# A change to a kernel

A Trainium2 kernel in raw Bass. Each change is traced through the code before it is run; then its result is given, and at the end why.

## The kernel

This version passes the check below. Parts that the changes do not touch are left out, as marked.

~~~python
from contextlib import ExitStack
import concourse.bass as bass
from concourse import mybir
F32 = mybir.dt.float32
F32R = mybir.dt.float32r
I32 = mybir.dt.int32
ALU = mybir.AluOpType
ACT = mybir.ActivationFunctionType
AX_X = mybir.AxisListType.X
P = 128
def gnn_moe(nc, x, src, dst, edge_attr, W1f, b1f, W2f, b2f, W1m, b1m, W2m, b2m,
            g_int, beta_int, g_bn, beta_bn, Wg, bg, bias, W1, b1, W2, b2, out):
    N, F = x.shape
    E = edge_attr.shape[0]
    NE, _, H = W1.shape
    TP = 125
    ROWS = ((0, TP // 16 * 16), (TP // 16 * 16, TP))
    NT = N // TP
    T = 4
    TE = P
# ... lines 21 to 25 left out
    KF = F // P
    KH = H // P
    F2 = 2 * F
    C = F2 // P
    EPS = 1e-5
    assert N == NT * TP and 0 < LAST <= 32 and NG % 4 == 0 and F == KF * P and F2 <= 512
    NPAD = N + N % 2
    HALF = [(0, 314), (314, NPAD)]
    PASSES = ((0, 0), (0, 1), (1, 0))
# ... lines 35 to 43 left out
    def spread(v, n):
        return v.rearrange("(a f) -> a f", a=1).broadcast_to((TP, n))
    whole = ExitStack()
    with whole:
        def sb(stack, name, shape, dt=F32, side="left"):
            return stack.enter_context(nc.sbuf_tensor(name, shape, dt, side=side))
        def ps(stack, name, shape, dt=F32):
            return stack.enter_context(nc.psum_tensor(name, shape, dt))
        def sems(stack, *names):
            return [stack.enter_context(nc.semaphore(n)) for n in names]
        x_sb = sb(whole, "x_sb", [TP, NT, F])
        xln = sb(whole, "xln", [TP, NT, F])
        ident = sb(whole, "ident", [P, P])
        ln_stats = sb(whole, "ln_stats", [TP, NT, 6])
# ... lines 58 to 64 stand in the diff
        ea_in = sems(whole, "ea_in0", "ea_in1")
        idx_in, idx_ok = sems(whole, "idx_in", "idx_ok")
        got_dst = sems(whole, *(f"got_dst{b}" for b in range(4)))
        got_src = sems(whole, *(f"got_src{b}" for b in range(4)))
        idx_num = sb(whole, "idx_num", [TE, NG, 2 * T])
        warm = sb(whole, "warm", [TP, 1])
        hv_hi, hv_lo = sems(whole, "hv_hi", "hv_lo")
        zg_stored = sems(whole, "zg_stored0", "zg_stored1")
        hv_stored = sems(whole, "hv_stored0", "hv_stored1")
# ... lines 74 to 76 left out
        hvT_hl = [[sb(msg_mem, f"hvT{b}_{n}", [P, KF, G], F32R, side="right") for n in ("hi", "lo")]
# ... lines 78 to 89 left out
        def load_ea(sp, g, b, short=False):
# ... lines 91 to 99 left out
        with ExitStack() as s:
# ... lines 101 to 113 left out
            (x_in, b_in, w_in2, zeroed, ident_ok, dve_done, std_ok, xln_ok, xT_psum, xT_hi, xT_lo, wab_hi,
             wab_lo0, wab_lo, row_psum, dst_ok, src_ok, ids_clear, ids_float, ids_psum, ids_spread) = sems(
# ... lines 116 to 118 left out
            wab_in = sems(s, "wdst_in", "wsrc_in")
            with nc.Block(no_gpsimd_drain=True) as block:
                @block.sync
                def _(sp):
                    for lo, up in ROWS:
                        sp.dma_start(x_sb[lo:up], x_v[lo:up]).then_inc(x_in, 16)
# ... lines 125 to 132 left out
                    for b, v in enumerate((b1f, b1m)):
                        sp.dma_start(b1_bc[:, b * F:(b + 1) * F], spread(v, F)).then_inc(b_in, 16)
                    load_ea(sp, 0, 0)
                    for b, w in enumerate((W1f, W1m)):
                        sp.dma_start(w1raw[:, :, b * F:(b + 1) * F],
                                     w[2 * F:3 * F, :].rearrange("(k p) n -> p k n", p=P)).then_inc(w_in2, 16)
                    for b, w in enumerate((W2f, W2m)):
                        sp.dma_start(w2raw[:, b * KF:(b + 1) * KF, :],
                                     w.rearrange("(k p) n -> p k n", p=P)).then_inc(w_in2, 16)
                    for t in range(NT):
                        sp.wait_ge(dst_ok, t + 1)
                        for lo, up in ROWS:
                            sp.dma_start(table_dst[t * TP + lo:t * TP + up, :],
                                         rows[0][lo:up, t, :]).then_inc(dst_stored, 16)
                    load_ea(sp, 1, 1)
                    for t in range(NT):
                        sp.wait_ge(src_ok, t + 1)
# ... lines 150 to 156 stand in the diff
                    nc.gpsimd.memset(row_int[:], -1).then_inc(ids_clear, 1)
                    nc.gpsimd.memset(warm[:], 1.0)
                    nc.gpsimd.memset(idx_num[:, NF, :], 0.0).then_inc(zeroed, 1)
                    nc.gpsimd.memset(ident[:], 0.0).then_inc(zeroed, 1)
                    pool.wait_ge(zeroed, 2)
                    nc.gpsimd.affine_select(out=ident[:], in_=ident[:], compare_op=ALU.not_equal, fill=1.0,
                                            base=0, pattern=[[-1, P]], channel_multiplier=1).then_inc(ident_ok, 1)
# ... lines 164 to 174 left out
                def _(dve):
                    dve.wait_ge(x_in, 32)
                    for t in range(NT):
                        nc.vector.bn_stats(ln_stats[:, t, :], x_sb[:, t, :]).then_inc(dve_done, 1)
                    for t in range(NT):
                        dve.wait_ge(dve_done, t + 1)
                        nc.vector.bn_aggr(ln_mv[:, t, :], ln_stats[:, t, :]).then_inc(dve_done, 1)
                    dve.wait_ge(dve_done, 2 * NT)
                    nc.vector.tensor_scalar(ln_std[:], ln_mv[:, :, 1], EPS, None, ALU.add).then_inc(dve_done, 1)
                    dve.wait_ge(std_ok, 1)
                    nc.vector.reciprocal(ln_std[:], ln_std[:]).then_inc(dve_done, 1)
                    dve.wait_ge(dve_done, 2 * NT + 2)
                    def normalize(t):
                        nc.vector.tensor_scalar(xln[:, t, :], x_sb[:, t, :], ln_mv[:, t, 0:1], ln_std[:, t:t + 1],
                                                ALU.subtract, ALU.mult).then_inc(xln_ok, 1)
                    def x_lo(t):
                        dve.wait_ge(xT_hi, t + 1)
                        nc.vector.tensor_tensor(xT_hl[1][:, :, t * TP:(t + 1) * TP], p_xT[t % 4],
                                                xT_hl[0][:, :, t * TP:(t + 1) * TP], ALU.subtract).then_inc(xT_lo, 1)
                    def dst_weights_lo(k):
                        dve.wait_ge(wab_hi, 1)
                        nc.vector.tensor_tensor(w1ab_hl[1][:, 0, k], w1ab[:, 0, k], w1ab_hl[0][:, 0, k],
                                                ALU.subtract).then_inc(wab_lo0, 1)
                    def add_bias(t):
                        dve.wait_ge(row_psum, t + 1)
                        nc.vector.tensor_tensor(rows[0][:, t, :], p_row[t % 4], b1_bc[:], ALU.add).then_inc(dst_ok, 1)
# ... lines 201 to 213 left out
                    nc.vector.tensor_tensor(w1ab_hl[1][:, 1], w1ab[:, 1], w1ab_hl[0][:, 1],
                                            ALU.subtract).then_inc(wab_lo, 1)
# ... lines 216 to 533 left out
                    groups(pe, step)
        edge_mem.close()
        agg = sb(whole, "agg", [TP, NT, F])
        raw1 = [sb(whole, f"raw1_{b}", [P, KF, H]) for b in range(2)]
# ... lines 538 to 543 stand in the diff
            sp.dma_start(raw1[b][:], W1[e].rearrange("(k p) n -> p k n", p=P)).then_inc(raw_in[b], 16)
            sp.dma_start(raw2[b][:], W2[e].rearrange("(k p) n -> p k n", p=P)).then_inc(raw_in[b], 16)
        with ExitStack() as s:
            mv = sb(s, "mv", [P, KF, 2])
            tmp = sb(s, "tmp", [P, 4, KF])
            msgT = sb(s, "msgT", [P, KF, G])
            msg = sb(s, "msg", [TE, 2, T, F], F32R)
            onehot = [sb(s, f"onehot{b}", [TE, T, N], F32R) for b in range(2)]
            node_id = sb(s, "node_id", [TE, N])
# ... lines 553 to 557 left out
            (chain, std2_ok, bn_ok, zero_ok, gate_ok, v_psum, msgT_ok, msg_psum,
             msg_hi, msg_lo, onehot_free, summed, agg_ok) = sems(
                s, "chain", "std2_ok", "bn_ok", "zero_ok", "gate_ok", "v_psum", "msgT_ok",
                "msg_psum", "msg_hi", "msg_lo", "onehot_free", "summed", "agg_ok")
            with nc.Block(no_gpsimd_drain=True) as block:
                @block.sync
                def _(sp):
# ... lines 565 to 567 left out
                    with sp.Fori(1, NQUAD) as i:
                        for b in range(4):
                            g = 4 * i + b
                            sp.wait_ge(hv_lo, g - 3)
                            load_hidden(sp, g, b)
                            sp.wait_ge(msgT_ok, KF * (g - 3))
# ... lines 574 to 579 stand in the diff
                                   allow_small_or_imprecise_dtypes=True).then_inc(ids_ok, 1)
                    def step(i, b, first=False, last=False):
                        if not (last and b >= 2):
                            split_hidden(pool, 4 * i + b + 2, (b + 2) % 4)
                        if last and b >= 2:
                            e = b - 2
                            pool.wait_ge(w1e_hi, e + 1)
                            nc.gpsimd.tensor_tensor(w1e[e][1][:], raw1[e][:], w1e[e][0][:],
                                                    ALU.subtract).then_inc(w1e_lo, 1)
                            pool.wait_ge(w2e_hi, e + 1)
                            nc.gpsimd.tensor_tensor(w2e[e][1][:], raw2[e][:], w2e[e][0][:],
                                                    ALU.subtract).then_inc(w2e_lo, 1)
                    groups(pool, step)
                @block.scalar
                def _(act):
                    def sigmoid(i, b):
                        act.wait_ge(gate_in[b], 16 * i + 16)
                        for j in range(KF):
                            nc.scalar.activation(gate[b][:, j, :], gate[b][:, j, :], ACT.Sigmoid,
                                                 bias=tmp[:, 3, j:j + 1],
                                                 scale=tmp[:, 1, j:j + 1]).then_inc(gate_ok, 1)
                    def step(i, b, first=False, last=False):
# ... lines 602 to 612 left out
                        if last:
                            act.wait_ge(raw_in[b // 2], 32)
                            if b % 2 == 0:
                                nc.scalar.copy(w1e[b // 2][0][:], raw1[b // 2][:]).then_inc(w1e_hi, 1)
                            else:
                                nc.scalar.copy(w2e[b // 2][0][:], raw2[b // 2][:]).then_inc(w2e_hi, 1)
                    nc.scalar.activation(warm[:], warm[:], ACT.Sqrt)
                    act.wait_ge(chain, 2)
                    nc.scalar.activation(tmp[:, 0, :], tmp[:, 0, :], ACT.Sqrt).then_inc(std2_ok, 1)
                    act.wait_ge(bn_ok, 1)
                    sigmoid(0, 0)
                    groups(act, step)
                    act.wait_ge(summed, 1)
# ... lines 626 to 632 stand in the diff
                    dve.wait_ge(chain, 1)
                    nc.vector.tensor_scalar(tmp[:, 0, :], mv[:, :, 1], EPS, None, ALU.add).then_inc(chain, 1)
                    nc.vector.tensor_tensor(tmp[:, 2, :], mv[:, :, 0], vecs[:, 2, :], ALU.add).then_inc(chain, 1)
                    dve.wait_ge(chain, 3)
                    nc.vector.tensor_tensor(tmp[:, 2, :], vecs[:, 2, :], tmp[:, 2, :],
                                            ALU.subtract).then_inc(chain, 1)
                    dve.wait_ge(std2_ok, 1)
                    nc.vector.reciprocal(tmp[:, 1, :], tmp[:, 0, :]).then_inc(chain, 1)
                    dve.wait_ge(chain, 5)
                    nc.vector.tensor_tensor(tmp[:, 1, :], tmp[:, 1, :], vecs[:, 0, :], ALU.mult).then_inc(chain, 1)
                    dve.wait_ge(chain, 6)
                    nc.vector.tensor_tensor(tmp[:, 3, :], tmp[:, 2, :], tmp[:, 1, :], ALU.mult).then_inc(chain, 1)
                    dve.wait_ge(chain, 7)
                    nc.vector.tensor_tensor(tmp[:, 3, :], tmp[:, 3, :], vecs[:, 1, :], ALU.add).then_inc(bn_ok, 1)
# ... lines 647 to 650 left out
                    def message(j, g, b, w=G):
                        dve.wait_ge(v_psum, KF * g + j + 1)
                        dve.wait_ge(gate_ok, KF * g + j + 1)
                        nc.vector.scalar_tensor_tensor(out=msgT[:, j, 0:w], in0=p_v[j][:, 0:w],
                                                       scalar=vecs[:, 3, j:j + 1], in1=gate[b][:, j, 0:w],
                                                       op0=ALU.add, op1=ALU.mult).then_inc(msgT_ok, 1)
# ... lines 657 to 665 left out
                    def step(i, b, first=False, last=False):
                        g = 4 * i + b
                        rows, nt = (LAST, 1) if last and b == 3 else (TE, T)
                        for j in range(KF):
                            dve.wait_ge(msg_hi, KF * g + j + 1)
                            nc.vector.tensor_tensor(msg[0:rows, 1, 0:nt, j * P:(j + 1) * P], p_msg[j][0:rows, 0:nt],
                                                    msg[0:rows, 0, 0:nt, j * P:(j + 1) * P],
                                                    ALU.subtract).then_inc(msg_lo, 1)
# ... lines 674 to 689 left out
                    nc.vector.tensor_copy(agg[:, 2:4, :], p_agg[1][:]).then_inc(agg_ok, 1)
                    nc.vector.tensor_copy(agg[:, 4, :], p_agg[2][:, 0, :]).then_inc(agg_ok, 1)
                @block.tensor
                def _(pe):
# ... lines 694 to 704 left out
                    def step(i, b, first=False, last=False):
                        g = 4 * i + b
                        for j in range(KF):
                            pe.wait_ge(msgT_ok, KF * g + j + 1)
                            for t, n in tiles(last and b == 3):
                                done = nc.tensor.transpose(p_msg[j][0:n, t, :], msgT[:, j, t * TE:t * TE + n],
                                                           ident[:])
                            done.then_inc(msg_psum, 1)
# ... lines 713 to 725 left out
                    for bank in p_agg:
                        nc.tensor.matmul(bank[:], zeros_r[:, 0:TP], zeros_r[:], start=True, stop=False)
                    pe.wait_ge(active_in, 16)
                    groups(pe, step)
                    for bank in p_agg:
                        last = nc.tensor.matmul(bank[:], zeros_r[:, 0:TP], zeros_r[:], start=False, stop=True)
                    last.then_inc(summed, 1)
        msg_mem.close()
        with ExitStack() as s:
            NH = 2 * KH
            ND = 3
            acc = sb(s, "acc", [TP, NT, F])
            weight = sb(s, "weight", [TP, NT, NE])
# ... lines 739 to 753 stand in the diff
            wT = sb(s, "wT", [NE, NT, TP])
            b1e = [sb(s, f"b1e{b}", [P, KH]) for b in range(2)]
            hid = [sb(s, f"hid{b}", [P, 314]) for b in range(4)]
            hT_hl = [[sb(s, f"hT{b}_{n}", [P, KH, NPAD], F32R) for n in ("hi", "lo")] for b in range(2)]
            p_h = [ps(s, f"p_h{b}", [P, 512]) for b in range(4)]
            p_y01 = [ps(s, f"p_y{b}", [P, 512]) for b in range(2)]
# ... lines 760 to 795 stand in the diff
                            sp.wait_ge(w1e_lo, e - 1)
                            sp.dma_start(raw1[b][:], W1[e].rearrange("(k p) n -> p k n", p=P)).then_inc(
                                raw_in[b], 16)
# ... lines 799 to 801 left out
                    for t in range(NT):
                        sp.wait_ge(y_added, NT * NE - NT + t + 1)
                        for lo, up in ROWS:
                            sp.dma_start(out_v[lo:up, t, :], acc[lo:up, t, :]).then_inc(out_in, 16)
# ... lines 806 to 826 stand in the diff
                        nc.gpsimd.tensor_tensor(xnT[:, :, cols], xnT_hl[0][:, :, cols], xnT_hl[1][:, :, cols],
                                                ALU.add).then_inc(xnT_ok, 1)
# ... lines 829 to 864 stand in the diff
                        act.wait_ge(h_psum, NH * (e - 1))
                        nc.scalar.copy(w1e[b][0][:], raw1[b][:]).then_inc(w1e_hi, 1)
                        nc.scalar.copy(b1e[b][:], b1T[:, bass.ds(e * KH, KH)]).then_inc(bias_ok, 1)
                    def split2(i, b):
                        act.wait_ge(y_psum, NT * (2 * i + b - 1))
                        nc.scalar.copy(w2e[b][0][:], raw2[b][:]).then_inc(w2e_hi, 1)
                    hidden(0, 0, first=True, start=True)
                    nc.scalar.activation(warm[:], warm[:], ACT.Exp)
                    hidden(0, 1, pieces=range(2), first=True)
                    act.wait_ge(log_ok, 1)
                    nc.scalar.activation(expd, diff, ACT.Exp).then_inc(exp_ok, 1)
                    hidden(0, 1, pieces=range(2, KH), first=True)
# ... lines 877 to 890 left out
                def _(dve):
                    done = [0]
                    def then(ins):
# ... lines 894 to 957 stand in the diff
                                                ALU.subtract).then_inc(w1e_lo, 1)
                    def split2(i, b):
                        dve.wait_ge(w2e_hi, 2 * i + b + 1)
                        nc.vector.tensor_tensor(w2e[b][1][:], raw2[b][:], w2e[b][0][:],
                                                ALU.subtract).then_inc(w2e_lo, 1)
                    def add(i, b, tiles=range(NT), first=False):
                        e = 2 * i + b
                        for t in tiles:
                            dve.wait_ge(y_psum, NT * e + t + 1)
                            if not first:
                                dve.wait_ge(y_added, NT * e - NT + t + 1)
                            nc.vector.scalar_tensor_tensor(out=acc[:, t, :], in0=p_y[(b + t) % 2],
                                                           scalar=weight[:, t, bass.ds(e, 1)],
                                                           in1=x_sb[:, t, :] if first else acc[:, t, :],
                                                           op0=ALU.mult, op1=ALU.add).then_inc(y_added, 1)
                    def pick(table, top, number, chosen):
                        then(nc.vector.tensor_reduce(top, table, AX_X, ALU.max))
                        then(nc.vector.tensor_tensor(pen, table, over_experts(top), ALU.is_lt))
                        then(nc.vector.scalar_tensor_tensor(out=pen, in0=pen, scalar=float(NE), in1=expert_id[:],
                                                            op0=ALU.mult, op1=ALU.add))
# ... lines 978 to 986 stand in the diff
                    then(nc.vector.scalar_tensor_tensor(out=rest, in0=pick1, scalar=-3.0e38, in1=logit,
                                                        op0=ALU.mult, op1=ALU.add))
                    pick(rest, top2, id2, pick2)
                    nc.vector.tensor_tensor(diff, top2, top1, ALU.subtract).then_inc(log_ok, 1)
                    hidden_lo(0, 1, range(KH - 1))
                    dve.wait_ge(exp_ok, 1)
                    then(nc.vector.tensor_scalar(w1st, expd, 1.0, None, ALU.add))
                    then(nc.vector.reciprocal(w1st, w1st))
                    then(nc.vector.tensor_tensor(w2nd, expd, w1st, ALU.mult))
                    then(nc.vector.tensor_tensor(pick1, pick1, over_experts(w1st), ALU.mult))
                    then(nc.vector.tensor_tensor(pick2, pick2, over_experts(w2nd), ALU.mult))
                    nc.vector.tensor_tensor(weight[:], pick1, pick2, ALU.add).then_inc(weight_ok, 1)
                    hidden_lo(0, 1, range(KH - 1, KH))
                    dve.wait_ge(weight_ok, 1)
# ... lines 1001 to 1003 left out
                    dve.wait_ge(wT_psum, 1)
                    nc.vector.tensor_copy(wT[:, 0:4, :], p_a[0:NE, 0:4 * TP].rearrange(
                        "e (t n) -> e t n", t=4)).then_inc(wT_ok, 1)
                    nc.vector.tensor_copy(wT[:, 4, :], p_b[0:NE, 0:TP]).then_inc(wT_ok, 1)
# ... lines 1008 to 1023 left out
                    hidden_lo(NE // 2 - 1, 1)
                    add(NE // 2 - 1, 0, early)
                    split2(NE // 2 - 1, 1)
                    add(NE // 2 - 1, 0, late)
                    before = NT * (NE - 1)
                    for t in range(NT):
                        dve.wait_ge(b2_psum, 1 + (t + 1) // 5)
                        dve.wait_ge(y_added, before)
                        bank = b2_bank[t // 2][0:TP, (t % 2) * F:(t % 2 + 1) * F]
                        nc.vector.tensor_tensor(acc[:, t, :], bank, acc[:, t, :], ALU.add).then_inc(b2_ok, 1)
                    dve.wait_ge(b2_ok, NT)
# ... lines 1035 to 1051 stand in the diff
                            last = nc.tensor.transpose(p_xnT[t][:, k, :], xln[:, t, k * P:(k + 1) * P],
                                                       ident[0:TP, 0:TP])
                        last.then_inc(xnT_psum, 1)
# ... lines 1055 to 1073 stand in the diff
                        pe.wait_ge(h_split, NH * e + NH)
                        for t in range(NT):
                            if not (first and t < 2):
                                pe.wait_ge(y_added, NT * e + t - 1)
                            q = 0
                            for k in range(KH):
                                for wp, dp in PASSES:
                                    last = nc.tensor.matmul(p_y[(b + t) % 2],
                                                            hT_hl[b][dp][:, k, t * TP:(t + 1) * TP],
                                                            w2e[b][wp][:, k, :], start=q == 0,
# ... lines 1084 to 1091 stand in the diff
                        for k in range(KF):
                            last = nc.tensor.matmul(p_log[:, t, :], xnT[:, k, t * TP:(t + 1) * TP], wg_sb[:, k, :],
                                                    start=k == 0, stop=k == KF - 1)
                    last.then_inc(log_psum, 1)
                    first_product(0, 1)
                    second_product(0, 0, first=True)
                    pe.wait_ge(weight_ok, 1)
                    pe.wait_ge(b1T_ok, 1)
                    for t in range(NT):
                        to = p_a[0:NE, t * TP:(t + 1) * TP] if t < 4 else p_b[0:NE, 0:TP]
                        last = nc.tensor.transpose(to, weight[:, t, :], ident[0:TP, 0:TP])
                    last.then_inc(wT_psum, 1)
# ... lines 1104 to 1108 left out
                    pe.wait_ge(wT_ok, 2)
                    for t in range(NT):
                        if t == 4:
                            pe.wait_ge(h_split, NH * NE)
                        bank = b2_bank[t // 2][0:TP, (t % 2) * F:(t % 2 + 1) * F]
# ... lines 1114 to 1136 left out
~~~

## The check

Each version is built for the chip and then run in the instruction-level simulator with its race detector on. The run must end, and the outputs must be finite and agree with the reference within bounds. A version can fail by a data race, a semaphore race, a deadlock, NaN or inf, wrong values, a read of memory that it has not written, or a refusal by the build. The simulator fills memory that was never written with NaN and refuses most reads of bytes that still belong to an earlier tile.

## Change 1, to the kernel above

~~~diff
--- before.py
+++ after.py
@@ -58,7 +58,7 @@
         ln_mv = sb(whole, "ln_mv", [TP, NT, 2])
         ln_std = sb(whole, "ln_std", [TP, NT])
         gate_stats = sb(whole, "gate_stats", [P, KF, NG * 6])
-        vecs = sb(whole, "vecs", [P, 4, KF])
+        vecs = sb(whole, "vecs", [P, 6, KF])
         dst_stored, src_stored, v_in, w1_split, w2_split = sems(
             whole, "dst_stored", "src_stored", "v_in", "w1_split", "w2_split")
         w2v_hl = [sb(whole, f"w2v_{n}", [P, KF, F], F32R) for n in ("hi", "lo")]
@@ -150,7 +150,7 @@
                         for lo, up in ROWS:
                             sp.dma_start(table_src[t * TP + lo:t * TP + up, :],
                                          rows[1][lo:up, t, :]).then_inc(src_stored, 16)
-                    for n, v in enumerate((g_int, beta_int, b2f, b2m)):
+                    for n, v in enumerate((g_int, beta_int, b2f, b2m, g_bn, beta_bn)):
                         sp.dma_start(vecs[:, n, :], column(v), allow_slow_non_contiguous=True).then_inc(v_in, 16)
                 @block.gpsimd
                 def _(pool):
@@ -538,6 +538,11 @@
         raw2 = [sb(whole, f"raw2_{b}", [P, KH, F]) for b in range(2)]
         w1e = [[sb(whole, f"w1e{b}_{n}", [P, KF, H], F32R) for n in ("hi", "lo")] for b in range(2)]
         w2e = [[sb(whole, f"w2e{b}_{n}", [P, KH, F], F32R) for n in ("hi", "lo")] for b in range(2)]
+        gate_b = sb(whole, "gate_b", [TP, 2, NE])
+        wg_sb = sb(whole, "wg_sb", [P, KF, NE])
+        b1_sb = sb(whole, "b1_sb", [NE * KH, P])
+        b2_sb = sb(whole, "b2_sb", [NE, F])
+        (n_in,) = sems(whole, "n_in")
         raw_in = sems(whole, "raw_in0", "raw_in1")
         w1e_hi, w1e_lo, w2e_hi, w2e_lo = sems(whole, "w1e_hi", "w1e_lo", "w2e_hi", "w2e_lo")
         def load_expert(sp, e, b):
@@ -574,6 +579,11 @@
                             load_gates(sp, g, b)
                     for b in range(2):
                         load_expert(sp, b, b)
+                    for n, v in enumerate((bg, bias)):
+                        sp.dma_start(gate_b[:, n, :], spread(v, NE)).then_inc(n_in, 16)
+                    sp.dma_start(wg_sb[:], Wg.rearrange("(k p) e -> p k e", p=P)).then_inc(n_in, 16)
+                    sp.dma_start(b1_sb[:], b1.rearrange("e (m p) -> (e m) p", p=P)).then_inc(n_in, 16)
+                    sp.dma_start(b2_sb[:], b2).then_inc(n_in, 16)
                 @block.gpsimd
                 def _(pool):
                     nc.gpsimd.iota(node_id[:], pattern=[[1, N]], base=0, channel_multiplier=0,
@@ -626,7 +636,7 @@
                     nc.scalar.copy(agg[:, 0:2, :], p_agg[0][:]).then_inc(agg_ok, 1)
                 @block.vector
                 def _(dve):
-                    dve.wait_ge(v_in, 64)
+                    dve.wait_ge(v_in, 96)
                     for j in range(KF):
                         last = nc.vector.bn_aggr(mv[:, j, :], gate_stats[:, j, :])
                     last.then_inc(chain, 1)
@@ -739,15 +749,11 @@
             xnT = sb(s, "xnT", [P, KF, NPAD])
             xnT_hl = [sb(s, f"xnT_{n}", [P, KF, NPAD], F32R) for n in ("hi", "lo")]
             b1T = sb(s, "b1T", [P, NE * KH])
-            ones = sb(s, "ones", [TP, TP])
-            bn_rows = sb(s, "bn_rows", [TP, 2, F])
-            gate_b = sb(s, "gate_b", [TP, 2, NE])
             dev = sb(s, "dev", [TP, NT, F])
-            sq = sb(s, "sq", [TP, NT, F])
-            rs = sb(s, "rs", [TP, F])
-            wg_sb = sb(s, "wg_sb", [P, KF, NE])
-            b1_sb = sb(s, "b1_sb", [NE * KH, P])
-            b2_sb = sb(s, "b2_sb", [NE, F])
+            st_rows = sb(s, "st_rows", [TP, 2, F])
+            bn_st = sb(s, "bn_st", [P, KF, 12])
+            bn_mv = sb(s, "bn_mv", [P, KF, 2])
+            bn_col = sb(s, "bn_col", [P, 5, KF])
             expert_id = sb(s, "expert_id", [TP, NT, NE])
             rt = sb(s, "rt", [TP, 5, NT, NE])
             rs1 = sb(s, "rs1", [TP, 8, NT])
@@ -760,36 +766,36 @@
             p_y = [bank[0:TP, 0:F] for bank in p_y01]
             p_a = ps(s, "p_a", [P, 512])
             p_b = ps(s, "p_b", [P, 512])
-            p_sum, p_var = p_h[0][0:TP, 0:F], p_h[1][0:TP, 0:F]
+            p_aggT = [[p_h[k][:, 0:4 * TP], p_h[2][:, k * TP:(k + 1) * TP]] for k in range(KF)]
+            p_scale, p_shift, p_st = p_h[3][0:TP, 0:F], p_b[0:TP, 0:F], p_a[0:TP, 0:2 * F]
             p_xnT = [bank[:, 0:KF * TP].rearrange("p (k n) -> p k n", k=KF)
-                     for bank in (p_h[2], p_h[3], p_y01[0], p_y01[1], p_b)]
+                     for bank in (p_h[0], p_h[1], p_h[2], p_b, p_y01[0])]
+            p_b1T = p_y01[1][:, 0:NE * KH]
             b2_bank = (p_a, p_b, p_h[0])
             p_log = p_b[0:TP, 0:NT * NE].rearrange("p (t e) -> p t e", t=NT)
-            (n_in, ids2_ok, ones_ok, chain2, pre_add, dev_ok, sum_psum, sq_ok, var_psum, std3_ok, std4_ok,
-             x1_ok, xn_ok, xnT_psum, xnT_hi, xnT_lo, log_psum, log_ok, exp_ok, weight_ok, wT_psum, wT_ok,
+            (ids2_ok, chain2, aggT_psum, bn_done, var_ok, std3_ok, scale_ok, shift_ok, st_psum, st_copied,
+             scaled, shifted, pool_norm, joined, eps_ok, std4_ok, x1_ok, ln_done, xn_ok, xnT_psum, xnT_hi, xnT_lo, log_psum, log_ok, exp_ok, weight_ok, wT_psum, wT_ok,
              b1_psum, b1T_ok, b2_psum, b2_ok, pad_ok, h_psum, hid_ok, h_split, y_psum, y_added, out_in,
-             bias_ok, xnT_ok, rs_ok, norm_ok) = sems(
-                s, "n_in", "ids2_ok", "ones_ok", "chain2", "pre_add", "dev_ok", "sum_psum", "sq_ok", "var_psum",
-                "std3_ok", "std4_ok", "x1_ok", "xn_ok", "xnT_psum", "xnT_hi_s", "xnT_lo_s", "log_psum",
+             bias_ok, xnT_ok) = sems(
+                s, "ids2_ok", "chain2", "aggT_psum", "bn_done", "var_ok", "std3_ok", "scale_ok", "shift_ok",
+                "st_psum", "st_copied", "scaled", "shifted", "pool_norm", "joined", "eps_ok", "std4_ok", "x1_ok",
+                "ln_done", "xn_ok", "xnT_psum", "xnT_hi_s", "xnT_lo_s", "log_psum",
                 "log_ok", "exp_ok", "weight_ok", "wT_psum", "wT_ok", "b1_psum", "b1T_ok", "b2_psum",
                 "b2_ok", "pad_ok", "h_psum", "hid_ok", "h_split", "y_psum", "y_added", "out_in", "bias_ok",
-                "xnT_ok", "rs_ok", "norm_ok")
+                "xnT_ok")
             logit, pick1, pick2, pen, rest = (rt[:, n] for n in range(5))
             top1, top2, diff, expd, id1, id2, w1st, w2nd = (rs1[:, n, :] for n in range(8))
             def over_experts(v):
                 return v.rearrange("p (t a) -> p t a", a=1).broadcast_to((TP, NT, NE))
             def over_nodes(v):
                 return v.rearrange("p (a e) -> p a e", a=1).broadcast_to((TP, NT, NE))
+            def parts(pieces, halves_first=False):
+                if halves_first:
+                    return [(q * KH + m, m, lo, up) for q, (lo, up) in enumerate(HALF) for m in pieces]
+                return [(2 * m + q, m, lo, up) for m in pieces for q, (lo, up) in enumerate(HALF)]
             with nc.Block(no_gpsimd_drain=True) as block:
                 @block.sync
                 def _(sp):
-                    for n, v in enumerate((g_bn, beta_bn)):
-                        sp.dma_start(bn_rows[:, n, :], spread(v, F)).then_inc(n_in, 16)
-                    for n, v in enumerate((bg, bias)):
-                        sp.dma_start(gate_b[:, n, :], spread(v, NE)).then_inc(n_in, 16)
-                    sp.dma_start(wg_sb[:], Wg.rearrange("(k p) e -> p k e", p=P)).then_inc(n_in, 16)
-                    sp.dma_start(b1_sb[:], b1.rearrange("e (m p) -> (e m) p", p=P)).then_inc(n_in, 16)
-                    sp.dma_start(b2_sb[:], b2).then_inc(n_in, 16)
                     with sp.Fori(1, NE // 2) as i:
                         for b in range(2):
                             e = 2 * i + b
@@ -806,21 +812,20 @@
                     sp.wait_ge(out_in, 32 * NT)
                 @block.gpsimd
                 def _(pool):
-                    pool.wait_ge(n_in, 16 * 7)
-                    for t in range(NT):
-                        nc.gpsimd.tensor_tensor(xln[:, t, :], xln[:, t, :], bn_rows[:, 1, :],
-                                                ALU.add).then_inc(pre_add, 1)
                     nc.gpsimd.iota(expert_id[:], pattern=[[0, NT], [1, NE]], base=0, channel_multiplier=0,
                                    allow_small_or_imprecise_dtypes=True).then_inc(ids2_ok, 1)
-                    pool.wait_ge(dev_ok, NT)
-                    pool.wait_ge(sq_ok, NT)
-                    pool.wait_ge(pre_add, NT)
-                    pool.wait_ge(rs_ok, 1)
+                    pool.wait_ge(st_copied, 1)
+                    nc.gpsimd.tensor_tensor(xln[:, ND - 1, :], xln[:, ND - 1, :], st_rows[:, 1, :],
+                                            ALU.add).then_inc(pool_norm, 1)
                     for t in range(ND, NT):
-                        nc.gpsimd.tensor_tensor(dev[:, t, :], dev[:, t, :], rs[:], ALU.mult).then_inc(norm_ok, 1)
-                    for t in range(ND, NT):
-                        pool.wait_ge(norm_ok, t - ND + 1)
-                        nc.gpsimd.tensor_tensor(dev[:, t, :], dev[:, t, :], xln[:, t, :], ALU.add).then_inc(norm_ok, 1)
+                        n = 1 + 3 * (t - ND)
+                        nc.gpsimd.tensor_tensor(dev[:, t, :], agg[:, t, :], st_rows[:, 0, :],
+                                                ALU.mult).then_inc(pool_norm, 1)
+                        nc.gpsimd.tensor_tensor(xln[:, t, :], xln[:, t, :], st_rows[:, 1, :],
+                                                ALU.add).then_inc(pool_norm, 1)
+                        pool.wait_ge(pool_norm, n + 2)
+                        nc.gpsimd.tensor_tensor(dev[:, t, :], dev[:, t, :], xln[:, t, :],
+                                                ALU.add).then_inc(pool_norm, 1)
                     for t in range(NT):
                         cols = slice(t * TP, (t + 1) * TP)
                         pool.wait_ge(xnT_lo, t + 1)
@@ -829,36 +834,36 @@
                 @block.scalar
                 def _(act):
                     nc.scalar.activation(warm[:], warm[:], ACT.Sqrt)
-                    for t in range(NT):
-                        act.wait_ge(dev_ok, t + 1)
-                        nc.scalar.activation(sq[:, t, :], dev[:, t, :], ACT.Square).then_inc(sq_ok, 1)
-                    act.wait_ge(chain2, 1)
-                    nc.scalar.activation(rs[:], rs[:], ACT.Sqrt).then_inc(std3_ok, 1)
-                    act.wait_ge(std4_ok, 1)
-                    nc.scalar.activation(ln_std[:], ln_std[:], ACT.Sqrt).then_inc(std4_ok, 1)
+                    act.wait_ge(var_ok, 1)
+                    nc.scalar.activation(bn_col[:, 1, :], bn_col[:, 0, :], ACT.Sqrt).then_inc(std3_ok, 1)
+                    act.wait_ge(b1_psum, 1)
+                    nc.scalar.copy(b1T[:], p_b1T).then_inc(b1T_ok, 1)
                     act.wait_ge(pad_ok, 2)
                     nc.scalar.copy(xnT_hl[0][:, :, N:NPAD], xnT[:, :, N:NPAD]).then_inc(pad_ok, 1)
+                    act.wait_ge(st_psum, 3)
+                    nc.scalar.copy(st_rows[:].rearrange("p a f -> p (a f)"), p_st).then_inc(st_copied, 1)
+                    for n, (lo, up) in enumerate(((0, ND), (ND, NT))):
+                        act.wait_ge(eps_ok, n + 1)
+                        nc.scalar.activation(ln_std[:, lo:up], ln_std[:, lo:up], ACT.Sqrt).then_inc(std4_ok, 1)
+                        for t in range(lo, up):
+                            act.wait_ge(xnT_psum, t + 1)
+                            nc.scalar.copy(xnT_hl[0][:, :, t * TP:(t + 1) * TP], p_xnT[t]).then_inc(xnT_hi, 1)
                     act.wait_ge(b1T_ok, 1)
-                    for t in range(NT):
-                        act.wait_ge(xnT_psum, t + 1)
-                        nc.scalar.copy(xnT_hl[0][:, :, t * TP:(t + 1) * TP], p_xnT[t]).then_inc(xnT_hi, 1)
                     for b in range(2):
                         nc.scalar.copy(b1e[b][:], b1T[:, b * KH:(b + 1) * KH]).then_inc(bias_ok, 1)
                     def hidden(i, b, pieces=range(KH), first=False, start=False):
                         e = 2 * i + b
                         act.wait_ge(bias_ok, e + 1)
-                        for m in pieces:
-                            for q, (lo, up) in enumerate(HALF):
-                                n = 2 * m + q
-                                act.wait_ge(h_psum, NH * e + n + 1)
-                                if not (start and n < 4):
-                                    act.wait_ge(h_split, NH * e + n - 3)
-                                if not first:
-                                    act.wait_ge(y_psum, NT * (e - 1))
-                                nc.scalar.activation(hT_hl[b][0][:, m, lo:up], p_h[n % 4][:, 0:up - lo], ACT.Relu,
-                                                     bias=b1e[b][:, m:m + 1])
-                                nc.scalar.activation(hid[n % 4][:, 0:up - lo], p_h[n % 4][:, 0:up - lo], ACT.Relu,
-                                                     bias=b1e[b][:, m:m + 1]).then_inc(hid_ok, 1)
+                        for n, m, lo, up in parts(pieces, start):
+                            act.wait_ge(h_psum, NH * e + n + 1)
+                            if not (start and n < 4):
+                                act.wait_ge(h_split, NH * e + n - 3)
+                            if not first:
+                                act.wait_ge(y_psum, NT * (e - 1))
+                            nc.scalar.activation(hT_hl[b][0][:, m, lo:up], p_h[n % 4][:, 0:up - lo], ACT.Relu,
+                                                 bias=b1e[b][:, m:m + 1])
+                            nc.scalar.activation(hid[n % 4][:, 0:up - lo], p_h[n % 4][:, 0:up - lo], ACT.Relu,
+                                                 bias=b1e[b][:, m:m + 1]).then_inc(hid_ok, 1)
                     def split1(i, b):
                         e = 2 * i + b
                         act.wait_ge(raw_in[b], 32 * i + 32)
@@ -894,64 +899,84 @@
                         done[0] += 1
                         ins.then_inc(chain2, 1)
                         dve.wait_ge(chain2, done[0])
-                    nc.vector.memset(ones[:], 1.0).then_inc(ones_ok, 1)
                     nc.vector.memset(xnT[:, :, N:NPAD], 0.0).then_inc(pad_ok, 1)
                     dve.wait_ge(pad_ok, 1)
                     nc.vector.tensor_copy(xnT_hl[1][:, :, N:NPAD], xnT[:, :, N:NPAD]).then_inc(pad_ok, 1)
-                    dve.wait_ge(sum_psum, 1)
-                    for t in range(NT):
-                        nc.vector.scalar_tensor_tensor(out=dev[:, t, :], in0=p_sum, scalar=-1.0 / N,
-                                                       in1=agg[:, t, :], op0=ALU.mult, op1=ALU.add).then_inc(dev_ok, 1)
-                    dve.wait_ge(var_psum, 1)
-                    then(nc.vector.tensor_scalar(rs[:], p_var, 1.0 / N, EPS, ALU.mult, ALU.add))
+                    for k in range(KF):
+                        dve.wait_ge(aggT_psum, k + 1)
+                        nc.vector.bn_stats(bn_st[:, k, 0:6], p_aggT[k][0]).then_inc(bn_done, 1)
+                    for k in range(KF):
+                        dve.wait_ge(aggT_psum, 2 * KF)
+                        nc.vector.bn_stats(bn_st[:, k, 6:12], p_aggT[k][1]).then_inc(bn_done, 1)
+                    for k in range(KF):
+                        dve.wait_ge(bn_done, KF + k + 1)
+                        nc.vector.bn_aggr(bn_mv[:, k, :], bn_st[:, k, :]).then_inc(bn_done, 1)
+                    dve.wait_ge(bn_done, 3 * KF)
+                    nc.vector.tensor_scalar(bn_col[:, 0, :], bn_mv[:, :, 1], EPS, None, ALU.add).then_inc(var_ok, 1)
                     dve.wait_ge(std3_ok, 1)
-                    then(nc.vector.reciprocal(rs[:], rs[:]))
-                    dve.wait_ge(n_in, 16 * 7)
-                    then(nc.vector.tensor_tensor(rs[:], rs[:], bn_rows[:, 0, :], ALU.mult))
-                    dve.sem_inc(rs_ok, 1)
-                    base = done[0]
-                    dve.wait_ge(dev_ok, NT)
-                    dve.wait_ge(sq_ok, NT)
-                    for t in range(ND):
-                        nc.vector.tensor_tensor(dev[:, t, :], dev[:, t, :], rs[:], ALU.mult).then_inc(chain2, 1)
-                    for t in range(ND):
-                        dve.wait_ge(chain2, base + t + 1)
-                        dve.wait_ge(pre_add, t + 1)
-                        nc.vector.tensor_tensor(dev[:, t, :], dev[:, t, :], xln[:, t, :], ALU.add).then_inc(chain2, 1)
-                    for t in range(NT):
-                        if t < ND:
-                            dve.wait_ge(chain2, base + ND + t + 1)
-                        else:
-                            dve.wait_ge(norm_ok, 2 * (NT - ND) - NT + t + 1)
+                    then(nc.vector.reciprocal(bn_col[:, 2, :], bn_col[:, 1, :]))
+                    nc.vector.tensor_tensor(bn_col[:, 2, :], bn_col[:, 2, :], vecs[:, 4, :],
+                                            ALU.mult).then_inc(scale_ok, 1)
+                    dve.wait_ge(scale_ok, 1)
+                    then(nc.vector.tensor_tensor(bn_col[:, 3, :], bn_mv[:, :, 0], bn_col[:, 2, :], ALU.mult))
+                    nc.vector.tensor_tensor(bn_col[:, 4, :], vecs[:, 5, :], bn_col[:, 3, :],
+                                            ALU.subtract).then_inc(shift_ok, 1)
+                    def normalize_sum(t):
                         nc.vector.scalar_tensor_tensor(out=x_sb[:, t, :], in0=dev[:, t, :], scalar=0.0,
                                                        in1=x_sb[:, t, :], op0=ALU.max, op1=ALU.add).then_inc(x1_ok, 1)
-                    for t in range(NT):
-                        dve.wait_ge(x1_ok, t + 1)
-                        nc.vector.bn_stats(ln_stats[:, t, :], x_sb[:, t, :]).then_inc(chain2, 1)
-                    for t in range(NT):
-                        dve.wait_ge(chain2, base + 2 * ND + t + 1)
-                        nc.vector.bn_aggr(ln_mv[:, t, :], ln_stats[:, t, :]).then_inc(chain2, 1)
-                    dve.wait_ge(chain2, base + 2 * ND + 2 * NT)
-                    done[0] = base + 2 * ND + 2 * NT
-                    nc.vector.tensor_scalar(ln_std[:], ln_mv[:, :, 1], EPS, None, ALU.add).then_inc(std4_ok, 1)
-                    dve.wait_ge(std4_ok, 2)
-                    then(nc.vector.reciprocal(ln_std[:], ln_std[:]))
-                    for t in range(NT):
-                        nc.vector.tensor_scalar(xln[:, t, :], x_sb[:, t, :], ln_mv[:, t, 0:1], ln_std[:, t:t + 1],
-                                                ALU.subtract, ALU.mult).then_inc(xn_ok, 1)
-                    dve.wait_ge(b1_psum, 1)
-                    nc.vector.tensor_copy(b1T[:], p_a[:, 0:NE * KH]).then_inc(b1T_ok, 1)
-                    for t in range(NT):
-                        dve.wait_ge(xnT_hi, t + 1)
-                        nc.vector.tensor_tensor(xnT_hl[1][:, :, t * TP:(t + 1) * TP], p_xnT[t],
-                                                xnT_hl[0][:, :, t * TP:(t + 1) * TP], ALU.subtract).then_inc(xnT_lo, 1)
-                    def hidden_lo(i, b, pieces=range(KH)):
-                        for m in pieces:
-                            for q, (lo, up) in enumerate(HALF):
-                                n = 2 * m + q
-                                dve.wait_ge(hid_ok, NH * (2 * i + b) + n + 1)
-                                nc.vector.tensor_tensor(hT_hl[b][1][:, m, lo:up], hid[n % 4][:, 0:up - lo],
-                                                        hT_hl[b][0][:, m, lo:up], ALU.subtract).then_inc(h_split, 1)
+                    def ln_statistics(lo, up):
+                        for t in range(lo, up):
+                            dve.wait_ge(x1_ok, t + 1)
+                            nc.vector.bn_stats(ln_stats[:, t, :], x_sb[:, t, :]).then_inc(ln_done, 1)
+                        for t in range(lo, up):
+                            dve.wait_ge(ln_done, lo + t + 1)
+                            nc.vector.bn_aggr(ln_mv[:, t, :], ln_stats[:, t, :]).then_inc(ln_done, 1)
+                        dve.wait_ge(ln_done, 2 * up)
+                        nc.vector.tensor_scalar(ln_std[:, lo:up], ln_mv[:, lo:up, 1], EPS, None,
+                                                ALU.add).then_inc(eps_ok, 1)
+                    def ln_apply(lo, up, half):
+                        dve.wait_ge(std4_ok, half + 1)
+                        then(nc.vector.reciprocal(ln_std[:, lo:up], ln_std[:, lo:up]))
+                        for t in range(lo, up):
+                            nc.vector.tensor_scalar(xln[:, t, :], x_sb[:, t, :], ln_mv[:, t, 0:1], ln_std[:, t:t + 1],
+                                                    ALU.subtract, ALU.mult).then_inc(xn_ok, 1)
+                    def ln_lo(lo, up):
+                        for t in range(lo, up):
+                            dve.wait_ge(xnT_hi, t + 1)
+                            nc.vector.tensor_tensor(xnT_hl[1][:, :, t * TP:(t + 1) * TP], p_xnT[t],
+                                                    xnT_hl[0][:, :, t * TP:(t + 1) * TP],
+                                                    ALU.subtract).then_inc(xnT_lo, 1)
+                    dve.wait_ge(st_psum, 1)
+                    for t in range(ND):
+                        nc.vector.tensor_tensor(dev[:, t, :], agg[:, t, :], p_scale, ALU.mult).then_inc(scaled, 1)
+                    dve.wait_ge(st_psum, 2)
+                    for t in range(ND - 1):
+                        nc.vector.tensor_tensor(xln[:, t, :], xln[:, t, :], p_shift,
+                                                ALU.add).then_inc(shifted, 1)
+                    for t in range(ND):
+                        dve.wait_ge(scaled, t + 1)
+                        if t < ND - 1:
+                            dve.wait_ge(shifted, t + 1)
+                        else:
+                            dve.wait_ge(pool_norm, 1)
+                        nc.vector.tensor_tensor(dev[:, t, :], dev[:, t, :], xln[:, t, :], ALU.add).then_inc(joined, 1)
+                    for t in range(ND):
+                        dve.wait_ge(joined, t + 1)
+                        normalize_sum(t)
+                    ln_statistics(0, ND)
+                    ln_apply(0, ND, 0)
+                    for t in range(ND, NT):
+                        dve.wait_ge(pool_norm, 1 + 3 * (t - ND + 1))
+                        normalize_sum(t)
+                    ln_lo(0, ND)
+                    ln_statistics(ND, NT)
+                    ln_apply(ND, NT, 1)
+                    ln_lo(ND, NT)
+                    def hidden_lo(i, b, pieces=range(KH), start=False):
+                        for n, m, lo, up in parts(pieces, start):
+                            dve.wait_ge(hid_ok, NH * (2 * i + b) + n + 1)
+                            nc.vector.tensor_tensor(hT_hl[b][1][:, m, lo:up], hid[n % 4][:, 0:up - lo],
+                                                    hT_hl[b][0][:, m, lo:up], ALU.subtract).then_inc(h_split, 1)
                     def split1(i, b):
                         dve.wait_ge(w1e_hi, 2 * i + b + 1)
                         nc.vector.tensor_tensor(w1e[b][1][:], raw1[b][:], w1e[b][0][:],
@@ -978,9 +1003,10 @@
                         then(nc.vector.tensor_reduce(number, pen, AX_X, ALU.min))
                         then(nc.vector.tensor_tensor(chosen, expert_id[:], over_experts(number), ALU.is_equal))
                     early, late = range(2), range(2, NT)
-                    hidden_lo(0, 0)
+                    hidden_lo(0, 0, start=True)
                     dve.wait_ge(log_psum, 1)
                     dve.wait_ge(ids2_ok, 1)
+                    dve.wait_ge(n_in, 16 * 5)
                     then(nc.vector.tensor_tensor(logit, p_log, over_nodes(gate_b[:, 0, :]), ALU.add))
                     then(nc.vector.tensor_tensor(logit, logit, over_nodes(gate_b[:, 1, :]), ALU.add))
                     pick(logit, top1, id1, pick1)
@@ -1035,17 +1061,27 @@
                     add(NE // 2 - 1, 1)
                 @block.tensor
                 def _(pe):
-                    pe.wait_ge(ones_ok, 1)
-                    for t in range(NT):
-                        last = nc.tensor.matmul(p_sum, ones[:], agg[:, t, :], start=t == 0, stop=t == NT - 1)
-                    last.then_inc(sum_psum, 1)
-                    pe.wait_ge(n_in, 16 * 7)
-                    nc.tensor.transpose(p_a[:, 0:NE * KH], b1_sb[:], ident[0:NE * KH, 0:NE * KH]).then_inc(
-                        b1_psum, 1)
-                    for t in range(NT):
-                        pe.wait_ge(sq_ok, t + 1)
-                        last = nc.tensor.matmul(p_var, ones[:], sq[:, t, :], start=t == 0, stop=t == NT - 1)
-                    last.then_inc(var_psum, 1)
+                    for k in range(KF):
+                        for t in range(4):
+                            last = nc.tensor.transpose(p_aggT[k][0][:, t * TP:(t + 1) * TP],
+                                                       agg[:, t, k * P:(k + 1) * P], ident[0:TP, 0:TP])
+                        last.then_inc(aggT_psum, 1)
+                    for k in range(KF):
+                        nc.tensor.transpose(p_aggT[k][1], agg[:, 4, k * P:(k + 1) * P],
+                                            ident[0:TP, 0:TP]).then_inc(aggT_psum, 1)
+                    pe.wait_ge(n_in, 16 * 5)
+                    nc.tensor.transpose(p_b1T, b1_sb[:], ident[0:NE * KH, 0:NE * KH]).then_inc(b1_psum, 1)
+                    def spread_column(to, n):
+                        for k in range(KF):
+                            last = nc.tensor.transpose(to[:, k * P:(k + 1) * P],
+                                                       bn_col[:, n, k:k + 1].broadcast_to((P, TP)), ident[:])
+                        return last
+                    pe.wait_ge(scale_ok, 1)
+                    spread_column(p_scale, 2).then_inc(st_psum, 1)
+                    spread_column(p_st[:, 0:F], 2)
+                    pe.wait_ge(shift_ok, 1)
+                    spread_column(p_shift, 4).then_inc(st_psum, 1)
+                    spread_column(p_st[:, F:2 * F], 4).then_inc(st_psum, 1)
                     for t in range(NT):
                         pe.wait_ge(xn_ok, t + 1)
                         for k in range(KF):
@@ -1055,19 +1091,20 @@
                     def first_product(i, b, first=False):
                         e = 2 * i + b
                         pe.wait_ge(w1e_lo, e + 1)
-                        for m in range(KH):
-                            for h, (lo, up) in enumerate(HALF):
-                                n = 2 * m + h
-                                if not (first and n < 4):
-                                    pe.wait_ge(hid_ok, NH * e + n - 3)
-                                q = 0
-                                for k in range(KF):
-                                    for wp, dp in PASSES:
-                                        last = nc.tensor.matmul(p_h[n % 4][:, 0:up - lo],
-                                                                w1e[b][wp][:, k, m * P:(m + 1) * P],
-                                                                xnT_hl[dp][:, k, lo:up], start=q == 0, stop=q == 5)
-                                        q += 1
-                                last.then_inc(h_psum, 1)
+                        for n, m, lo, up in parts(range(KH), first):
+                            if first and n == KH:
+                                pe.wait_ge(xnT_lo, NT)
+                                pe.wait_ge(pad_ok, 3)
+                            if not (first and n < 4):
+                                pe.wait_ge(hid_ok, NH * e + n - 3)
+                            q = 0
+                            for k in range(KF):
+                                for wp, dp in PASSES:
+                                    last = nc.tensor.matmul(p_h[n % 4][:, 0:up - lo],
+                                                            w1e[b][wp][:, k, m * P:(m + 1) * P],
+                                                            xnT_hl[dp][:, k, lo:up], start=q == 0, stop=q == 5)
+                                    q += 1
+                            last.then_inc(h_psum, 1)
                     def second_product(i, b, first=False):
                         e = 2 * i + b
                         pe.wait_ge(w2e_lo, e + 1)
@@ -1084,8 +1121,7 @@
                                                             stop=q == 3 * KH - 1)
                                     q += 1
                             last.then_inc(y_psum, 1)
-                    pe.wait_ge(xnT_lo, NT)
-                    pe.wait_ge(pad_ok, 3)
+                    pe.wait_ge(xnT_lo, ND)
                     first_product(0, 0, first=True)
                     pe.wait_ge(xnT_ok, NT)
                     for t in range(NT):
~~~

### Trace

1. Hunks in order.
- `vecs` grows from 4 to 6 rows, and its load loop adds `g_bn, beta_bn` (`v_in` now totals 96).
- `gate_b`, `wg_sb`, `b1_sb`, `b2_sb` and `n_in` move to `whole`. Their five DMAs move into the message block.
- The DVE wait on `v_in` becomes 96.
- The last block drops `ones`, `bn_rows`, `sq`, `rs` and adds `st_rows`, `bn_st`, `bn_mv`, `bn_col`.
- The PSUM views are remapped and the semaphore list is replaced. `parts` is new.
- Pool, ACT and DVE get a new normalisation split 3/2 by `ND = 3`.
- PE gets transposes of `agg`, spread columns, and a first product in halves order.

2. Sizes. N = NT*TP with TP = 125, and `HALF` together with tile indices 0 to 4 gives NT = 5, N = 625, NPAD = 626. `F2 <= 512` and `F == KF * P` allow at most F = 256, KF = 2. KH is not printed. `range(2, KH)` makes it at least 3, and `n < 4` suggests 4. The moved tensors add 512 B (`b1_sb`), 1024 B (`b2_sb`) and a few small rows. The last block drops 5 KiB for `sq` and more for `bn_rows`. The total cannot be formed, and the growth is small.

3. Do the semaphore lists match? The tuple holds 28 names up to `wT_ok`, 11 from `b1_psum` to `out_in`, then `bias_ok, xnT_ok`: 41. The strings count 28, 11 and 2 as well, in the same order.

4. DMA counts. Six `vecs` loads give 96 and the wait is 96, so no partial sum can satisfy it. Five loads feed `n_in`, and both PE and DVE wait for `16 * 5` = 80, the full total. PE waits before reading `b1_sb`, and its reads of `wg_sb` and `b2_sb` come later. DVE waits before `gate_b`. Whether an unprinted line still waits on `v_in` at 64 cannot be seen.

5. `agg` on PE: the removed `ones_ok` wait ordered only `ones`. The old first matmul read `agg` after that wait alone, and `agg` is written in the preceding `nc.Block`, so the block end is what orders it. The new transposes read `agg` at the same place.

6. Statistics. `p_aggT[k][0]` is `p_h[k][:, 0:500]`, 2000 B of one bank. The tails lie in `p_h[2]` at columns 0:125 and 125:250. Could DVE read `p_h[2]` while PE writes the k = 1 tail? Tails are read only after `aggT_psum` reaches `2 * KF` = 4, that is after every such write. The first-part reads at 1 and 2 touch `p_h[0]` and `p_h[1]`, while PE has moved on to another bank. `bn_stats` raises `bn_done` to 4. The aggregates wait for 3 (k0 first, k1 first, k0 tail) and 4, then raise it to 6, which is awaited.

7. Scale and shift. `var_ok` 1, ACT Sqrt to row 1, `std3_ok` 1, reciprocal to row 2 awaited by `then`, multiply with `vecs[:, 4, :]`, and `scale_ok` awaited. Row 3 = mean*scale is awaited, and row 4 = beta - row 3 raises `shift_ok`. So agg*scale + xln + shift equals the former (agg - mean)*rs*g + beta + xln. Row indices 4 and 5 of `vecs` are g_bn and beta_bn.

8. `spread_column`: the input is `[P, TP]` with column step 0, the identity `[P, P]`, the output `[TP, P]`, giving element (r, k*128+p) = bn_col[p, n, k]. The partition dimension steps normally, and only the free step is zero. The Trainium skill describes the transpose as in.T @ identity and allows weight column steps around zero for fast load. `st_psum` goes to 1 after `p_scale` (`p_h[3]`), 2 after `p_shift` (`p_b`), 3 after both halves of `p_st` (`p_a`, 512 fp32, one bank). DVE reads `p_h[3]` at 1 while PE writes `p_a` or `p_b`, and reads `p_b` at 2 while PE writes `p_a`. ACT reads `p_a` at 3. No bank is shared at one time.

9. Pool. It waits for `st_copied` and adds into `xln[:, 2, :]` (count 1). For t = 3 the counts are 2 and 3, wait 3, then 4. For t = 4 they are 5 and 6, wait 6, then 7. DVE waits 1 for tile 2, then `1 + 3 * 1` = 4 and 7. Pool operands are all SBUF (`st_rows` is the copied form), as the engine requires. DVE updates only `xln` tiles 0 and 1, so no tile has two unordered writers.

10. DVE join. `scaled` reaches 3 and `shifted` reaches 2, awaited per tile. `joined` reaches 3 and each `normalize_sum` waits its own count. Each instruction has at most one PSUM tensor input.

11. LayerNorm halves. `ln_done`: stats 1 to 3, aggregates wait 1, 2, 3 and end at 6. For lo = 3 stats make 7 and 8, and `lo + t + 1` gives 7 and 8. The end is 10 = `2 * up`. `eps_ok` 1 and 2 pair with `std4_ok` 1 and 2 over disjoint columns of `ln_std`. Is `xln` overwritten while Pool still reads it? Pool's last read of tile 4 is behind count 7, awaited before `ln_apply(ND, NT, 1)`.

12. Deadlock question: ACT copies tiles 0 to 2 before waiting `eps_ok` 2. PE transposes those at `xn_ok` 1 to 3, DVE gets `xnT_hi` 3 in `ln_lo(0, ND)`, then produces `eps_ok` 2. ACT's earlier waits (`b1_psum`, `pad_ok` 2, `st_psum` 3) need only `std3_ok`, already given. The chain advances.

13. Reused banks. `p_xnT` takes `p_h[0..2]`, `p_b`, `p_y01[0]`. Statistics reads of `p_h[0..2]` precede `bn_done`, and `p_b` shift reads precede the `shifted` waits, both before `xn_ok`. `p_b1T` in `p_y01[1]` is read by ACT before its `b1T_ok` wait. `second_product` comes after `h_split`, hence after that copy. `p_log` in `p_b` waits `xnT_ok` NT, hence `xnT_lo` 5.

14. Early first product. `xnT_lo >= ND` covers columns 0:375, and half 0 needs 0:314. It also frees `p_h[0..2]`, while `p_h[3]` was last read before `scaled` 3, awaited earlier on DVE. At `n == KH`, PE waits `xnT_lo` 5 and `pad_ok` 3 before columns 314:626. Tiles 3 and 4 are still read from `p_b` and `p_y01[0]`, not written then.

15. Order of pieces. `first_product(0, 0, first=True)`, `hidden(0, 0, first=True, start=True)` and `hidden_lo(0, 0, start=True)` all use q*KH + m. The later calls all use 2m + q. Since n runs 0, 1, 2, ... in either, the waits `n + 1` and `n - 3` still name the right slot.

16. Weighing: `chain2` now grows only through `then`, so `done[0]` stays exact. The riskiest new access is the first product overwriting `p_h` banks and reading a partly built `xnT_hl`. It is closed by `pe.wait_ge(xnT_lo, ND)` with the later wait at `n == KH`. The remaining risk is the zero-step stationary operand and unprinted lines. The forecast is a pass.

Verdict before the run: it passes the check (chance of passing: 87 in 100).

### Result

The version passed the check. It also gave the right result on a Trainium2 chip.

## Why change 1 passed

A near version failed with a data race:

~~~text
PsumBankConflict: PSUM bank conflict (core 0): DVE READ(p_h2) and the earlier PE WRITE(p_h2) both use PSUM bank 2, partitions 0-31, and nothing orders them: the earlier instruction is PE instruction #3616 and engine DVE is only synchronized with PE instructions through #3615.
Prior Instruction I-5646 :  PE Matmult out=[dt.float32@p_h2_set+125:[[512, 128], [1, 125]]] in=[dt.float32@ident_set:[[128, 125], [1, 125]], dt.float32@agg_set+1152:[[1280, 125], [1, 128]]] start_tensor_calc=True stop_tensor_calc=True is_transpose=True tile_size=(128, 128) tile_position=(0, 0)  update:S[aggT_psum]++1
[cut]
~~~

From that version to this one (the hunks that bear on the fault; one other is left out):

~~~diff
--- before.py
+++ after.py
@@ -768,5 +768,5 @@
             p_b = ps(s, "p_b", [P, 512])
             p_aggT = [[p_h[k][:, 0:4 * TP], p_h[2][:, k * TP:(k + 1) * TP]] for k in range(KF)]
-            p_st = p_h[3][0:TP, 0:2 * F]
+            p_scale, p_shift, p_st = p_h[3][0:TP, 0:F], p_b[0:TP, 0:F], p_a[0:TP, 0:2 * F]
             p_xnT = [bank[:, 0:KF * TP].rearrange("p (k n) -> p k n", k=KF)
                      for bank in (p_h[0], p_h[1], p_h[2], p_b, p_y01[0])]
@@ -907,5 +907,5 @@
                         nc.vector.bn_stats(bn_st[:, k, 0:6], p_aggT[k][0]).then_inc(bn_done, 1)
                     for k in range(KF):
-                        dve.wait_ge(aggT_psum, KF + k + 1)
+                        dve.wait_ge(aggT_psum, 2 * KF)
                         nc.vector.bn_stats(bn_st[:, k, 6:12], p_aggT[k][1]).then_inc(bn_done, 1)
                     for k in range(KF):
@@ -949,8 +949,8 @@
                     dve.wait_ge(st_psum, 1)
                     for t in range(ND):
-                        nc.vector.tensor_tensor(dev[:, t, :], agg[:, t, :], p_st[:, 0:F], ALU.mult).then_inc(scaled, 1)
+                        nc.vector.tensor_tensor(dev[:, t, :], agg[:, t, :], p_scale, ALU.mult).then_inc(scaled, 1)
                     dve.wait_ge(st_psum, 2)
                     for t in range(ND - 1):
-                        nc.vector.tensor_tensor(xln[:, t, :], xln[:, t, :], p_st[:, F:2 * F],
+                        nc.vector.tensor_tensor(xln[:, t, :], xln[:, t, :], p_shift,
                                                 ALU.add).then_inc(shifted, 1)
                     for t in range(ND):
@@ -1072,10 +1072,15 @@
                     pe.wait_ge(n_in, 16 * 5)
                     nc.tensor.transpose(p_b1T, b1_sb[:], ident[0:NE * KH, 0:NE * KH]).then_inc(b1_psum, 1)
-                    for n, ready in enumerate((scale_ok, shift_ok)):
-                        pe.wait_ge(ready, 1)
+                    def spread_column(to, n):
                         for k in range(KF):
-                            last = nc.tensor.transpose(p_st[:, n * F + k * P:n * F + (k + 1) * P],
-                                                       bn_col[:, 2 * n + 2, k:k + 1].broadcast_to((P, TP)), ident[:])
-                        last.then_inc(st_psum, 1)
+                            last = nc.tensor.transpose(to[:, k * P:(k + 1) * P],
+                                                       bn_col[:, n, k:k + 1].broadcast_to((P, TP)), ident[:])
+                        return last
+                    pe.wait_ge(scale_ok, 1)
+                    spread_column(p_scale, 2).then_inc(st_psum, 1)
+                    spread_column(p_st[:, 0:F], 2)
+                    pe.wait_ge(shift_ok, 1)
+                    spread_column(p_shift, 4).then_inc(st_psum, 1)
+                    spread_column(p_st[:, F:2 * F], 4).then_inc(st_psum, 1)
                     for t in range(NT):
                         pe.wait_ge(xn_ok, t + 1)
~~~

The rule comes from the message and a skill page. Two engines must not touch one PSUM bank and quadrant unordered, even at disjoint columns.

Both tails of `agg` share one bank: `p_h[2][:, k * TP:(k + 1) * TP]`, columns 0:125 and 125:250. The near version waited `dve.wait_ge(aggT_psum, KF + k + 1)`, which is 3 for k = 0. At 3 the k = 0 tail is finished, but PE may still be writing the k = 1 tail. The message names exactly that write, `p_h2_set+125`, and says DVE is synchronized only through #3615, one instruction short of #3616. Here `dve.wait_ge(aggT_psum, 2 * KF)` makes both tail reads wait for 4, so PE has finished both tail writes.

The scale and shift had the same shape. In the near version both lay in `p_h[3]`. DVE read the scale half after `st_psum` 1, while PE, released by `shift_ok`, could write the shift half. The message does not name this pair; it is a likely second conflict, not reported by the run shown. Now `p_scale` is in `p_h[3]`, `p_shift` in `p_b` and `p_st` in `p_a`, so DVE reads one bank while PE writes another. ACT reads `p_a` only at `st_psum` 3.

The trace in hindsight. The forecast was right. Step 6 decided it: it asked about `p_h[2]` and closed the question with `2 * KF` = 4. Step 8 closed the sibling in the scale and shift banks.

Step 9 is false in "DVE updates only `xln` tiles 0 and 1": `ln_apply` later writes all five tiles, ordered after Pool by `pool_norm` 1, 4 and 7. Step 12 is false in "need only std3_ok": `b1_psum` needs `n_in` 80, `pad_ok` 2 needs two DVE increments, and `st_psum` 3 needs `scale_ok` and `shift_ok`. None of these waits on ACT's later work, so the chain still advances.

Step 2 guessed KH. The chip's right result settles the zero-step transpose operand that step 16 left open.

To carry over. When transposes or statistics are packed as column slices of one PSUM bank, check that the reader's wait covers every write by the other engine to that bank that is not itself held back until the read is done, and not only the write to the slice it reads. Where the writer must go on while the reader works, check that their slices lie in different banks, or at least in different quadrants.
